# A change to a kernel

A Trainium2 kernel in raw Bass for eight cores. Each change is traced through the code before it is run; then its result is given, and at the end why.

## The inputs

From the reference program:

~~~python
kernel_name = 'mk_dlrm_tower_d1_rec_r8_9a5cf5'
~~~

The reference program's inputs, by name, type and shape, before any split over the cores:

~~~text
dense_ctx: float32 [512, 16]
ids: int32 [512, 48]
tbl_0: float32 [125000, 32]
tbl_1: float32 [1250, 32]
tbl_2: float32 [1000, 32]
tbl_3: float32 [1000, 32]
tbl_4: float32 [125000, 32]
tbl_5: float32 [1250, 32]
tbl_6: float32 [1250, 32]
tbl_7: float32 [1250, 32]
tbl_8: float32 [1250, 32]
tbl_9: float32 [12500, 32]
tbl_10: float32 [1000, 32]
tbl_11: float32 [1250, 32]
tbl_12: float32 [1250, 32]
tbl_13: float32 [1250, 32]
tbl_14: float32 [1000, 32]
tbl_15: float32 [12500, 32]
tbl_16: float32 [12500, 32]
tbl_17: float32 [125000, 32]
tbl_18: float32 [1000, 32]
tbl_19: float32 [12500, 32]
tbl_20: float32 [125000, 32]
tbl_21: float32 [125000, 32]
tbl_22: float32 [12500, 32]
tbl_23: float32 [1250, 32]
tbl_24: float32 [1000, 32]
tbl_25: float32 [1000, 32]
tbl_26: float32 [1000, 32]
tbl_27: float32 [12500, 32]
tbl_28: float32 [1000, 32]
tbl_29: float32 [12500, 32]
tbl_30: float32 [1250, 32]
tbl_31: float32 [125000, 32]
tbl_32: float32 [1250, 32]
tbl_33: float32 [12500, 32]
tbl_34: float32 [1250, 32]
tbl_35: float32 [1000, 32]
tbl_36: float32 [1250, 32]
tbl_37: float32 [12500, 32]
tbl_38: float32 [1250, 32]
tbl_39: float32 [1250, 32]
tbl_40: float32 [1000, 32]
tbl_41: float32 [1000, 32]
tbl_42: float32 [12500, 32]
tbl_43: float32 [1000, 32]
tbl_44: float32 [12500, 32]
tbl_45: float32 [1000, 32]
tbl_46: float32 [1250, 32]
tbl_47: float32 [1000, 32]
W_top1: float32 [208, 512]
b_top1: float32 [512]
W_top2: float32 [512, 256]
b_top2: float32 [256]
W_top3: float32 [256, 1]
L0_rec_W0: float32 [2304, 128]
L0_rec_b0: float32 [128]
L0_rec_W1: float32 [3072, 128]
L0_rec_b1: float32 [128]
~~~

## The kernel

This version passes the check below. Parts that the changes do not touch are left out, as marked.

~~~python
from collections import namedtuple
from contextlib import ExitStack
import numpy as np
import concourse.bass as bass
from concourse import mybir
F32 = mybir.dt.float32
F32R = mybir.dt.float32r
F16 = mybir.dt.float16
I32 = mybir.dt.int32
ALU = mybir.AluOpType
ACT = mybir.ActivationFunctionType
AX_X = mybir.AxisListType.X
CORES = 8
NF, K = 48, 32
BATCH = 512 // CORES
C0, HID = 128, 64
N = 512
TB = N // K
TILES = BATCH // TB
NB = 6
NG = 16
NJ1 = HID // NG
NFB = NF // NB
HALF = N // 2
N1, N2, ND = 512, 256, 16
M1, M2 = N1 // 128, N2 // 128
N_BIAS = 2 + M1 + 2 * M2
O_ROW = 64
LANES0 = O_ROW + NF
X0_ROWS = [slice(0, NF), slice(O_ROW, LANES0)]
SPARE = [slice(NF, O_ROW), slice(LANES0, 128)]
GATHERS0 = TB // 2
QUARTER = HALF // 2
FPG = 128 // TB
GATHERS = NF // FPG
RIDING = len(range(0, 2 * GATHERS0, FPG))
IDS = GATHERS0 + (TILES - 1) * GATHERS - RIDING
XLO = 64
XROWS = XLO + NF
# ... lines 40 to 51 left out
     [0, 1, 2, 3, 4, 5, 12, 14, 17, 30, 31, 32, 33, 38, 40, 41]],
    [[10, 11, 12, 13, 14, 15, 16, 17, 28, 29, 34, 35, 40, 41, 46, 47],
     [4, 5, 24, 25, 26, 27, 30, 31, 32, 33, 36, 37, 38, 39, 42, 43]],
    [[6, 7, 8, 9, 10, 11, 22, 23, 24, 25, 26, 27, 28, 29, 46, 47],
     [0, 1, 2, 3, 4, 5, 36, 37, 38, 39, 40, 41, 42, 43, 44, 45]],
]
NI0 = (NB, 4)
CH0, CH1 = sum(NI0), NB * NJ1
SEL_A1, SEL_A0, SEL_B = 0, NJ1, NJ1 + 2
RAW_A0 = NJ1 * NG
RAW_B = RAW_A0 + 2 * 128
RAW = RAW_B + NB * NFB
W1_LOADS = [slice(0, 2), slice(2, NJ1)]
# ... lines 65 to 76 stand in the diff
        (1, 2, 0, None, 1, 4, 1), (1, 2, 1, None, 1, 4, 1), (1, 2, 2, None, 1, 4, 1), (1, 2, 3, None, 1, 4, 1),
        (1, 3, 0, None, 1, 4, 1), (1, 3, 1, None, 2, 2, 2), (1, 3, 2, None, 1, 4, 1), (1, 3, 3, None, 2, 3, 1),
    ]
    return [Step(q, *p) for q, p in enumerate(plan)]
# ... lines 81 to 88 stand in the diff
GATHER_AFTER = (2, 3, 3, 6, 8, 9, 10, 11, 12)
assert GATHERS_FIRST + len(GATHER_AFTER) == (TILES - 2) * GATHERS
SPLIT_LOTS = [[slice(lot.start, lot.stop - min(s.F for s in STEPS if (s.layer, s.j) == (layer, j)))
               for j, lot in enumerate(lots)] for layer, lots in enumerate(W_LOTS)]
def find(layer, tile, j, half=None):
    return next(s for s in STEPS if (s.layer, s.tile, s.j) == (layer, tile, j) and s.half in (None, half))
def before(kind, q):
    return sum({"D": s.D, "P": s.P, "F": s.F}[kind] for s in STEPS[:max(q, 0)])
def steps_with(kind, q):
    return sum({"D": s.D, "P": s.P}[kind] > 0 for s in STEPS[:max(q + 1, 0)])
def lots_of(count):
# ... lines 100 to 119 stand in the diff
SPLIT_K_IN = {t: find(0, t, 1).q + 3 for t in range(1, TILES)}
SPLIT_X_AFTER = {t: (find(1, 0, 0, 0) if t == 1 else STEPS[find(0, t, 0).q - 3]) for t in range(1, TILES)}
def pair_lanes():
    rows = np.full((2, CH0, 128), -1)
    done = set()
    for j in range(2):
        for i in range(NI0[j]):
            for big_f in range(len(COVER)):
                for lane, g in enumerate(COVER[big_f][j]):
                    f = NB * big_f + i
                    if (min(f, g), max(f, g)) in done:
                        continue
                    done.add((min(f, g), max(f, g)))
                    rows[0, NB * j + i, NFB * lane + big_f] = f * NF + g
                    if f != g:
                        rows[1, NB * j + i, NFB * lane + big_f] = g * NF + f
    assert len(done) == NF * (NF + 1) // 2
    return rows
def selections():
    a0 = np.zeros((128, 2, 128), np.float32)
    a1 = np.zeros((128, NJ1, NG), np.float32)
    b = np.zeros((128, NB, NFB), np.float32)
    for lane in range(128):
        big_g, big_f = divmod(lane, NFB)
        for j in range(2):
            g = COVER[big_f][j][big_g]
            a0[[g, XLO + g], j, lane] = 1
    for big_g in range(NG):
        for j in range(NJ1):
            a1[[NJ1 * big_g + j, HID + NJ1 * big_g + j], j, big_g] = 1
    for big_f in range(NFB):
        for i in range(NB):
            b[[NB * big_f + i, O_ROW + NB * big_f + i], i, big_f] = 1
    return np.concatenate([part.reshape(128, -1) for part in (a1, a0, b)], axis=1).astype(np.float16)
def tower_kernel(nc, tables, ids, select, w0_pairs, bias_w1, dense_t, wt1, wt2, y):
# ... lines 155 to 162 stand in the diff
        rows = sb("rows", [128, IDS], I32)
        x0 = sb("x0", [128, HALF], F32)
        gathered = sb("gathered", [128, TILES - 1, GATHERS * K], F32)
        x_raw = sb("x_raw", [NF, 2, N], F32)
        x_dram = [nc.dram_tensor(f"x_{t}", (GATHERS, FPG, TB, K), F32, kind="Internal").ap() for t in range(TILES)]
        x_stack = sb("x_stack", [128, 2, N], F32R)
        k_stack = sb("k_stack", [128, 2, N], F32R)
        sel = sb("sel", [128, SEL_B, 128], F32R)
        B = sb("B", [128, B_SLOTS, NB, N], F32)
        at = (nc.sbuf_base + 31) // 32 * 32
        c_p = sb("c_p", [128, DEPTH, P_MOST * N], F32)
        lo_p = nc.alloc_sbuf_tensor_at("lo_p", [128, DEPTH, P_MOST * N], F32R, offset=at)
        c_f = sb("c_f", [128, DEPTH, F_MOST * N], F32)
        hi_p = sb("hi_p", [128, DEPTH, P_MOST * N], F32R)
        hi_d = sb("hi_d", [128, DEPTH, D_MOST * N], F32R)
        lo_d = sb("lo_d", [128, DEPTH, D_MOST * N], F32R)
# ... lines 179 to 181 left out
        w_full = [sb("w0_full", [128, CH0, C0], F32),
                  bias_and_w1[:, N_BIAS:].rearrange("p (c n) -> p c n", n=C0)]
        w_hi = [sb("w0_hi", [128, CH0, C0], F32R), sb("w1_hi", [128, CH1, C0], F32R)]
        w_lo = [sb("w0_lo", [128, CH0, C0], F32R), sb("w1_lo", [128, CH1, C0], F32R)]
        r1 = sb("r1", [128, N], F32)
        s0 = sb("s0", [128, BATCH], F32)
        s1 = sb("s1", [128, BATCH], F32)
        wt1_sb = w_full[0][:].rearrange("p c n -> p (c n)")[:, 0:2 * N1].rearrange("p (c n) -> p c n", c=2)
        wt2_sb = sb("wt2_sb", [128, M1, N2], F32)
        h1 = sb("h1", [128, M1, BATCH], F32)
        h2 = sb("h2", [128, M2, BATCH], F32)
        y_sb = sb("y_sb", [1, BATCH], F32)
# ... lines 194 to 209 stand in the diff
            if s.layer and s.tile == TILES - 1:
                return [(z[:, 0:HALF], slice(half * HALF, (half + 1) * HALF)) for half, z in enumerate((z0[1], z0[0]))]
            if s.layer:
                return [(z1[:, c:c + n], slice(0, n))]
# ... lines 214 to 220 stand in the diff
        w1_in = [sem(f"w1_in_{lot}") for lot in range(len(W1_LOADS))]
        mlp_in = sem("mlp_in")
# ... lines 223 to 231 stand in the diff
        x_hi = sem("x_hi")
        x_lo = sem("x_lo")
        x_raw_out = [sem(f"x_raw_out_{t}") for t in range(TILES)]
# ... lines 235 to 241 stand in the diff
        w_hi_ready = [sem("w0_hi_ready"), sem("w1_hi_ready")]
        w_lo_ready = [sem("w0_lo_ready"), sem("w1_lo_ready")]
        A_ready = sem("A_ready")
        prod_d = sem("prod_d")
        prod_p = sem("prod_p")
        prod_f = sem("prod_f")
        hi_d_ready = sem("hi_d_ready")
        hi_p_ready = sem("hi_p_ready")
        lo_d_ready = sem("lo_d_ready")
        lo_p_ready = sem("lo_p_ready")
        used_f = sem("used_f")
        used_d = sem("used_d")
        used_p = sem("used_p")
# ... lines 255 to 263 left out
        h2_psum = sem("h2_psum")
        h2_ready = [sem("h2_ready_act"), sem("h2_ready_dve")]
        y_psum = sem("y_psum")
        y_ready = sem("y_ready")
        y_out = sem("y_out")
        block = ctx.enter_context(nc.Block())
        def relus_before(tile, half=None):
            return (half or 0) if tile == 0 else tile + 1
        def wait_summed(eng, s):
            assert s.P or s.D
            if s.P:
                eng.wait_ge(used_p, steps_with("P", s.q))
# ... lines 276 to 289 stand in the diff
            sp.dma_start(sel_raw, select).then_inc(sel_in, 16)
            sp.dma_start(pairs_raw, w0_pairs.rearrange("p (h s l) -> p h s l", h=2, s=CH0)).then_inc(w0_in, 16)
            def load_w1(n):
                lot = W1_LOADS[n]
                here = slice(N_BIAS + lot.start * NB * C0 if n else 0, N_BIAS + lot.stop * NB * C0)
                sp.dma_start(bias_and_w1[:, here], bias_w1[:, here]).then_inc(w1_in[n], 16)
            sp.wait_ge(x0_in[0], 16 * (GATHERS0 // 2))
            load_w1(0)
            def send_x(t):
                first = RIDING if t == 1 else 0
                if t == 1:
                    sp.wait_ge(x0_in[1], 16 * (GATHERS0 // 2))
                    for e, lanes in enumerate(SPARE):
                        sp.dma_start(x_dram[t][0:RIDING].rearrange("j f b k -> (j f) b k")
                                     .rearrange("(g e) b k -> e b g k", e=2)[e],
                                     x0[lanes, :].rearrange("p (g k) -> p g k", k=K)).then_inc(x_raw_out[t], 16)
                sp.wait_ge(gather_done[t], 16 * (GATHERS - first))
                sp.dma_start(x_dram[t][first:].rearrange("j f b k -> (f b) j k"),
                             gathered[:, t - 1, first * K:].rearrange("p (j k) -> p j k", k=K)
# ... lines 309 to 314 left out
            def load_B(t, p):
                lo, hi = B_PARTS[p]
                if t >= B_SLOTS:
                    sp.wait_ge(prod_f, before("F", find(1, t - B_SLOTS, NJ1 - 1).q + 1))
                sp.dma_start(B[:, t % B_SLOTS, lo:hi, :], x_dram[t].rearrange("j f b k -> (j f) (b k)")
                             .rearrange("(o F i) n -> o F i n", i=NB, o=1)[:, :, lo:hi, :]
                             .to_broadcast([NG, NFB, hi - lo, N])).then_inc(B_in[t][p], 16)
            def place(t):
# ... lines 323 to 325 left out
                load_B(t, 1)
            place(1)
            load_w1(1)
            sp.wait_ge(zeroed, 2)
            sp.dma_start(s0[0:ND, :], dense_t).then_inc(dense_in, 16)
            sp.dma_start(wt2_sb[:], wt2.rearrange("(c p) n -> p c n", p=128)).then_inc(mlp_in, 16)
            for t in range(2, TILES):
                place(t)
            sp.wait_ge(used_f, find(0, TILES - 1, 1).q + 1)
            sp.dma_start(wt1_sb, wt1.rearrange("(c p) n -> p c n", p=128)).then_inc(mlp_in, 16)
            sp.wait_ge(y_ready, 1)
            sp.dma_start(y, y_sb[:]).then_inc(y_out, 16)
# ... lines 338 to 347 stand in the diff
            for g in range(GATHERS0):
                pool.indirect_dma_start(x0[:, g * K:(g + 1) * K], None, tables,
                                        bass.IndirectOffsetOnAxis(rows[:, g:g + 1], 0)
                                        ).then_inc(x0_in[g // (GATHERS0 // 2)], 16)
            def gather(t, j):
                at = GATHERS0 + (t - 1) * GATHERS + j - RIDING
                pool.indirect_dma_start(gathered[:, t - 1, j * K:(j + 1) * K], None, tables,
                                        bass.IndirectOffsetOnAxis(rows[:, at:at + 1], 0)
                                        ).then_inc(gather_done[t], 16)
            def lo_parts(s):
                for lot in lots_of(s.P):
                    pool.wait_ge(hi_p_ready, before("P", s.q) + lot.stop)
                    pool.tensor_tensor(part(lo_p, s, s.P)[:, lot, :], part(c_p, s, s.P)[:, lot, :],
                                       part(hi_p, s, s.P)[:, lot, :].bitcast(F32),
                                       ALU.subtract).then_inc(lo_p_ready, lot.stop - lot.start)
            def split_x(t):
                pool.wait_ge(lo_p_ready, before("P", SPLIT_X_AFTER[t].q + 1))
                pool.wait_ge(x_hi, t)
                pool.tensor_tensor(x_stack[XLO:XROWS, t % 2, :], x_raw[:, t % 2, :],
                                   x_stack[0:NF, t % 2, :].bitcast(F32), ALU.subtract).then_inc(x_lo, 1)
# ... lines 368 to 371 left out
            for _ in range(GATHERS_FIRST):
                gather(*later.pop(0))
            for s in STEPS:
                if s.P:
# ... lines 376 to 379 left out
                for _ in range(GATHER_AFTER.count(s.q)):
                    gather(*later.pop(0))
        @block.scalar
        def _(act):
            act.wait_ge(sel_in, 16)
            act.activation(sel[:, SEL_A1:SEL_A0, :].rearrange("p j (g f) -> p (j g) f", f=NFB),
                           sel_raw[:, 0:RAW_A0].rearrange("p (c o) -> p c o", o=1)
                           .to_broadcast([128, RAW_A0, NFB]), ACT.Copy).then_inc(sel_ready, 1)
            act.activation(sel[:, SEL_A0:SEL_B, :], sel_raw[:, RAW_A0:RAW_B].rearrange("p (s l) -> p s l", s=2),
                           ACT.Copy).then_inc(sel_ready, 1)
            def hi_weights(layer, j):
                lot = SPLIT_LOTS[layer][j]
                if layer:
                    act.wait_ge(w1_in[j // 2], 16)
                else:
# ... lines 395 to 412 stand in the diff
                if t >= 3:
                    act.wait_ge(A_ready, find(0, t - 2, 1).q + 1)
                act.activation(x_stack[0:NF, t % 2, :], x_raw[:, t % 2, :], ACT.Copy).then_inc(x_hi, 1)
            def hi_parts_d(s):
                n = cols(s)[1]
                if s.D:
                    wait_d_free(act, s)
                for d in range(s.D):
                    g = before("D", s.q) + d
# ... lines 422 to 429 stand in the diff
                    act.wait_ge(prod_p, before("P", s.q) + made.stop)
                    act.activation(part(hi_p, s, s.P)[:, lot, :], part(c_p, s, s.P)[:, lot, :],
                                   ACT.Copy).then_inc(hi_p_ready, lot.stop - lot.start)
            def relu_0(t, half=None):
                last = find(0, t, len(NI0) - 1, half)
                c, n = cols(last)
                wait_summed(act, last)
                if t >= 2:
                    act.wait_ge(A_ready, find(1, t - 2, NJ1 - 1).q + 1)
                z = sums_of(last)[0][0]
                act.activation(k_stack[0:HID, t % 2, c:c + n], z[0:HID], ACT.Relu,
                               bias=biases[0:HID, 0:1]).then_inc(k_hi, 1)
                act.wait_ge(k_hi, relus_before(t, half) + 1)
                act.activation(z, z, ACT.Relu, bias=biases[:, 0:1]).then_inc(relu0, 1)
            def relu_1(t, half=None):
                if half == 0:
                    act.wait_ge(half_summed, 1)
                else:
                    wait_summed(act, find(1, t, NJ1 - 1))
                if t:
                    act.wait_ge(sum1, t)
                sums, at = sums_of(find(1, t, NJ1 - 1))[half or 0]
                act.activation(r1[:, at], sums, ACT.Relu, bias=biases[:, 1:2]).then_inc(relu1, 1)
# ... lines 453 to 462 stand in the diff
                if s == find(0, 0, 0, 1):
                    relu_0(0, 0)
                if s == find(1, 0, 0, 1):
                    hi_weights(1, 2)
                if s == find(1, 0, 1, 1):
                    hi_weights(1, 3)
                if s == find(1, 0, 0, 0):
                    relu_0(0, 1)
                for t in range(TILES - 1):
                    if s.q == RELU_1_AFTER[t]:
                        relu_1(t)
            for s in STEPS:
                hi_parts_d(s)
                if s.P:
# ... lines 477 to 487 left out
            for m in range(0, M1, 2):
                act.wait_ge(h1_psum, m + 1)
                act.activation(h1[:, m, :], h1_banks[m][:, 0:BATCH], ACT.Relu,
                               bias=biases[:, 2 + m:3 + m]).then_inc(h1_ready[0], 1)
            act.wait_ge(h2_psum, 1)
            act.activation(h2[:, 0, :], h2_banks[0][:, 0:BATCH], ACT.Relu,
                           bias=biases[:, 2 + M1:3 + M1]).then_inc(h2_ready[0], 1)
            act.wait_ge(y_psum, 1)
            act.activation(y_sb[:], y_bank[0:1, 0:BATCH], ACT.Copy).then_inc(y_ready, 1)
        @block.vector
        def _(dve):
            dve.memset(x_stack[32:64].bitcast(F32), 0.0).then_inc(zeroed, 1)
            dve.memset(s0[0:HID, :], 0.0).then_inc(zeroed, 1)
            def sum_w0(j):
                lot = W_LOTS[0][j]
                dve.wait_ge(w0_in, 16)
                dve.tensor_tensor(w_full[0][:, lot, :], pairs_raw[:, 0, lot, :], pairs_raw[:, 1, lot, :],
                                  ALU.add).then_inc(w0_summed, 1)
            def lo_weights(layer, j):
                lot = SPLIT_LOTS[layer][j]
                if not layer:
                    dve.wait_ge(w0_summed, j + 1)
# ... lines 510 to 524 stand in the diff
                        dve.wait_ge(B_in[s.tile][p], 16)
# ... lines 526 to 554 stand in the diff
                if s == STEPS[0]:
# ... lines 556 to 563 stand in the diff
                    wait_d_free(dve, s)
                for d in range(s.D):
                    g = before("D", s.q) + d
                    dve.wait_ge(hi_d_ready, g + 1)
                    dve.tensor_tensor(part(lo_d, s, s.D)[:, d, :], c_d[g % 2][:, 0:n],
                                      part(hi_d, s, s.D)[:, d, :].bitcast(F32), ALU.subtract).then_inc(lo_d_ready, 1)
            def split_k(t, half=None):
                last = find(0, t, len(NI0) - 1, half)
                c, n = cols(last)
                dve.wait_ge(relu0, relus_before(t, half) + 1)
                dve.tensor_tensor(k_stack[HID:, t % 2, c:c + n], sums_of(last)[0][0][0:HID],
                                  k_stack[0:HID, t % 2, c:c + n].bitcast(F32),
                                  ALU.subtract).then_inc(k_lo, 1)
            def sum_0(t, half=None):
                last = find(0, t, len(NI0) - 1, half)
                c, n = cols(last)
                dve.wait_ge(relu0, relus_before(t, half) + 1)
                dve.tensor_reduce(s0[HID:, t * TB + c // K:t * TB + (c + n) // K],
                                  sums_of(last)[0][0][HID:].rearrange("p (b k) -> p b k", k=K),
                                  AX_X, ALU.add).then_inc(sum0, 1)
            def sum_1(t, half=None):
                first, n = (0, N) if half is None else (half * HALF, HALF)
                dve.wait_ge(relu1, t + (half or 0) + 1)
                dve.tensor_reduce(s1[:, t * TB + first // K:t * TB + (first + n) // K],
                                  r1[:, first:first + n].rearrange("p (b k) -> p b k", k=K),
                                  AX_X, ALU.add).then_inc(sum1, 1)
            dve.wait_ge(sel_in, 16)
            dve.tensor_copy(sel_b0.rearrange("p s (g f) -> p s g f", f=NFB),
                            sel_raw[:, RAW_B:].rearrange("p (s o f) -> p s o f", s=NB, o=1)
                            .to_broadcast([128, NB, NG, NFB])).then_inc(sel_b0_ready, 1)
# ... lines 594 to 597 left out
            def after(s):
                if s == find(0, 0, 1, 1):
                    split_k(0, 0)
                    sum_0(0, 0)
                if s == find(1, 0, 1, 0):
                    split_k(0, 1)
                if s == find(1, 0, 0, 1):
                    sum_0(0, 1)
                for t in range(TILES - 1):
                    if s.q == RELU_1_AFTER[t] + 1:
                        sum_1(t)
                if s.layer and s.j == 0 and 0 < s.tile < TILES - 1:
                    sum_0(s.tile)
                if s.q == SPLIT_K_IN[TILES - 1]:
# ... lines 612 to 619 stand in the diff
                    lo_weights(1, 1)
                if s == find(1, 0, 1, 1):
                    lo_weights(1, 2)
                if s == find(0, 1, 0):
                    lo_weights(1, 3)
                lo_parts_d(s)
                after(s)
            sum_1(TILES - 1, 0)
            sum_1(TILES - 1, 1)
            dve.wait_ge(mlp_in, 16 * 2)
            for m in range(1, M1, 2):
                dve.wait_ge(h1_psum, m + 1)
                dve.tensor_scalar(h1[:, m, :], h1_banks[m][:, 0:BATCH], biases[:, 2 + m:3 + m], 0.0,
                                  ALU.add, ALU.max).then_inc(h1_ready[1], 1)
            dve.wait_ge(h2_psum, 2)
            dve.tensor_scalar(h2[:, 1, :], h2_banks[1][:, 0:BATCH], biases[:, 3 + M1:4 + M1], 0.0,
# ... lines 636 to 691 stand in the diff
                rounds = [[sums] for sums in sums_of(s)] if s == STEPS[-1] else [sums_of(s)]
                def add(sums, weight, products, start=False, stop=False):
                    for z, at in sums:
                        last = pe.matmul(z, weight, products[:, at], start=start, stop=stop)
# ... lines 696 to 709 stand in the diff
                            (0, s.P, hi_p, lo_p, lo_p_ready, before("P", s.q), used_p)):
                        for i in range(count):
                            pe.wait_ge(ready, n_before + i + 1)
                            w = NB * s.j + first + i
                            ends = i == count - 1
                            add(sums, hi_of[:, w, :], part(hi, s, count)[:, i, :])
                            add(sums, hi_of[:, w, :], part(lo, s, count)[:, i, :])
                            last = add(sums, lo_of[:, w, :], part(hi, s, count)[:, i, :],
                                       stop=closes(s) and ends and (first == 0 or not s.P))
                            if ends and used_up:
                                last.then_inc(used, 1)
                            between()
                    if not used_up:
                        last.then_inc(half_summed, 1)
            def h1_of_s0(m):
                pe.matmul(h1_banks[m][:, 0:BATCH], wt1_sb[:, 0, m * 128:(m + 1) * 128], s0[:], start=True, stop=False)
            def start_mlp():
                pe.wait_ge(sum0, relus_before(TILES))
                pe.wait_ge(zeroed, 2)
                pe.wait_ge(dense_in, 16)
                pe.wait_ge(mlp_in, 16 * 2)
                pe.wait_ge(relu0, relus_before(TILES))
                pe.wait_ge(relu1, TILES - 1)
# ... lines 733 to 760 stand in the diff
                        pe.wait_ge(k_lo, relus_before(TILES))
# ... lines 762 to 774 stand in the diff
                chunks(s, between)
            start_mlp()
            pe.wait_ge(relu1, TILES)
            h1_of_s0(M1 - 1)
            pe.wait_ge(sum1, TILES + 1)
            for m in range(M1):
                pe.matmul(h1_banks[m][:, 0:BATCH], wt1_sb[:, 1, m * 128:(m + 1) * 128], s1[:], start=False,
                          stop=True).then_inc(h1_psum, 1)
            pe.wait_ge(lo_d_ready, before("D", len(STEPS)))
            pe.wait_ge(prod_f, before("F", len(STEPS)))
            for c in range(M1):
                pe.wait_ge(h1_ready[c % 2], c // 2 + 1)
                for m in range(M2):
                    last = pe.matmul(h2_banks[m][:, 0:BATCH], wt2_sb[:, c, m * 128:(m + 1) * 128], h1[:, c, :],
                                     start=c == 0, stop=c == M1 - 1)
                    if c == M1 - 1:
                        last.then_inc(h2_psum, 1)
            for m in range(M2):
                pe.wait_ge(h2_ready[m], 1)
                last = pe.matmul(y_bank[0:1, 0:BATCH], wt3_sb[:, m:m + 1], h2[:, m, :], start=m == 0, stop=m == M2 - 1)
            last.then_inc(y_psum, 1)
def kernel(**inputs):
    import concourse.bacc as _bacc
    from concourse.bass_utils import run_bass_kernel_spmd as _run
    tables = [np.asarray(inputs[f"tbl_{f}"]) for f in range(NF)]
    sizes = [t.shape[0] for t in tables]
    starts = np.concatenate([[0], np.cumsum(sizes)[:-1]]).astype(np.int32)
    def by_lane(a):
        quarters = a[:TB].reshape(2, 2, GATHERS0 // 2, NF).transpose(1, 3, 0, 2).reshape(2, NF, GATHERS0)
        riding = a[TB:2 * TB, :RIDING * FPG].reshape(TB, GATHERS0, 2).transpose(2, 0, 1)
        first = np.concatenate([quarters[0], riding[0], quarters[1], riding[1]])
        rest = a[TB:].reshape(TILES - 1, TB, GATHERS, FPG).transpose(3, 1, 0, 2).reshape(128, -1)
        return np.concatenate([first, rest[:, RIDING:]], axis=1)
# ... lines 808 to 810 left out
    w1 = np.asarray(inputs["L0_rec_W1"]).reshape(NFB, NB, NG, NJ1, C0)
    wt1 = np.asarray(inputs["W_top1"])
    nz = HID + C0
    arrays = {
        "tables": np.concatenate(tables),
        "select": selections(),
# ... lines 817 to 828 left out
    bases = by_lane(np.broadcast_to(starts, (BATCH, NF)))
    per_core = []
    for core in range(CORES):
        own = slice(core * BATCH, (core + 1) * BATCH)
# ... lines 833 to 836 left out
    for name, a in {**arrays, **per_core[0]}.items():
        args[name] = nc.dram_tensor(name, a.shape, mybir.dt.from_np(a.dtype), kind="ExternalInput").ap()
# ... lines 839 to 842 left out
~~~

## The check

Each version is built for the chip and then run in the instruction-level simulator with its race detector on. The run must end, and the outputs must be finite and agree with the reference within bounds. A version can fail by a data race, a semaphore race, a deadlock, NaN or inf, wrong values, a read of memory that it has not written, or a refusal by the build. The simulator fills memory that was never written with NaN and refuses most reads of bytes that still belong to an earlier tile. The race detector takes semaphore waits and drains, with what follows from them, as order. Queue order serves between TensorE's matmuls and transposes, except in the row-tile case below; on another engine it does not order a compute instruction's write after an earlier compute instruction's read, whatever the distance. It also counts as data races, when nothing orders them, two engines on one PSUM bank and 32-partition quadrant, reads included; two matmuls from different row tiles of one tiling mode into one bank and quadrant; and two Pool instructions in which different Q7 cores both read or both write the same 16 partitions, the cores being counted from each operand's start partition. A wait on an engine's compute instruction covers its earlier compute instructions. Most reads of SBUF or PSUM bytes last written under another tensor's name are refused, padding included.

## Change 1, to the kernel above

~~~diff
--- before.py
+++ after.py
@@ -65,12 +65,13 @@
 W_LOTS = [[slice(0, NB), slice(NB, CH0)], [slice(NB * j, NB * (j + 1)) for j in range(NJ1)]]
 B_PARTS = [(0, 3), (3, NB)]
 WARM_UP = 14
-B0_PAIRS = (1, 2, 0)
+WARM_UP_BETWEEN = 8
+B0_LOTS = (slice(4, NB), slice(0, 4))
 Step = namedtuple("Step", "q layer tile j half D P F")
 def make_steps():
     plan = [
-        (0, 0, 0, 0, 2, 0, 4), (0, 0, 1, 0, 0, 2, 2), (0, 0, 0, 1, 2, 2, 2), (0, 0, 1, 1, 1, 1, 2),
-        (1, 0, 0, 0, 2, 2, 2), (1, 0, 1, 0, 1, 2, 3), (1, 0, 0, 1, 1, 1, 4), (1, 0, 1, 1, 0, 2, 4),
+        (0, 0, 0, 0, 1, 2, 3), (0, 0, 1, 0, 0, 2, 2), (0, 0, 0, 1, 1, 2, 3), (0, 0, 1, 1, 1, 1, 2),
+        (1, 0, 0, 0, 1, 2, 3), (1, 0, 1, 0, 1, 2, 3), (1, 0, 0, 1, 1, 2, 3), (1, 0, 1, 1, 1, 2, 3),
         (0, 1, 0, None, 1, 3, 2), (0, 1, 1, None, 1, 1, 2), (1, 0, 2, None, 1, 3, 2), (1, 0, 3, None, 2, 2, 2),
         (0, 2, 0, None, 1, 3, 2), (0, 2, 1, None, 1, 2, 1), (1, 1, 0, None, 1, 4, 1), (1, 1, 1, None, 2, 2, 2),
         (1, 1, 2, None, 2, 3, 1), (1, 1, 3, None, 0, 4, 2), (0, 3, 0, None, 2, 3, 1), (0, 3, 1, None, 0, 3, 1),
@@ -81,8 +82,7 @@
 STEPS = make_steps()
 for _s in STEPS:
     assert _s.F >= 1 and _s.D + _s.P + _s.F == (NB if _s.layer else NI0[_s.j])
-assert not STEPS[0].P
-D_MOST, P_MOST, F_MOST = 2, 4, 2
+D_MOST, P_MOST, F_MOST = 2, 4, 3
 DEPTH = 3
 B_SLOTS = 3
 GATHERS_FIRST = 3
@@ -100,20 +100,23 @@
     return [slice(i, min(i + 2, count)) for i in range(0, count, 2)]
 def product_lots(s):
     return lots_of(s.P) if s.P == P_MOST else [slice(0, s.P)]
+def f_lots(s):
+    return [slice(s.F - 2, s.F), slice(0, s.F - 2)] if s == STEPS[0] else [slice(0, s.F)]
 def cols(s):
     return (0, N) if s.half is None else (s.half * HALF, HALF)
+def frees(q):
+    return q - (DEPTH if STEPS[q].half is None else 2 * DEPTH)
 def closes(s):
     return s.j == (NJ1 - 1 if s.layer else len(NI0) - 1)
 A_DEPTH = 3
-MAKE = {s.q: (s.q - A_DEPTH, 0) for s in STEPS}
-MAKE[find(0, 0, 1, 1).q] = (0, 2)
-MAKE[find(1, 0, 0, 0).q] = (find(0, 0, 0, 1).q, 5)
+MAKE = {s.q: (s.q - A_DEPTH, 0) for s in STEPS[find(1, 0, 0, 0).q:]}
+MAKE[find(1, 0, 0, 0).q] = (find(0, 0, 1, 1).q, 2)
 MAKE[find(1, 0, 0, 1).q] = (find(1, 0, 0, 0).q, 5)
 MAKE[find(0, 1, 0).q] = (find(1, 0, 0, 1).q, 2)
 for _t in range(1, TILES):
     for _s in (find(0, _t, 0), find(1, _t, 0)):
         MAKE[_s.q] = max(MAKE[_s.q], (_s.q - A_DEPTH, 4))
-for _s in STEPS[A_DEPTH + 1:]:
+for _s in STEPS[find(1, 0, 1, 0).q:]:
     MAKE[_s.q] = max(MAKE[_s.q], MAKE[_s.q - 1])
 RELU_0_AFTER = {t: find(0, t, 1).q + 2 for t in range(1, TILES)}
 RELU_1_AFTER = [find(1, t, NJ1 - 1).q + 2 for t in range(TILES - 1)]
@@ -155,8 +158,8 @@
     with ExitStack() as ctx:
         def sb(name, shape, dt):
             return ctx.enter_context(nc.sbuf_tensor(name, shape, dt))
-        def bank(name):
-            return ctx.enter_context(nc.psum_tensor(name, [128, N], F32))
+        def bank_pair(name):
+            return ctx.enter_context(nc.psum_tensor(name, [128, 2 * N], F32))
         def sem(name):
             return ctx.enter_context(nc.semaphore(name))
         ids_and_bases = sb("ids_and_bases", [128, 2, IDS], I32)
@@ -194,16 +197,21 @@
         flat_p = c_p[:].rearrange("p a n -> p (a n)")
         sel_raw = flat_p[:, 0:RAW // 2].bitcast(F16)
         pairs_raw = flat_p[:, RAW // 2:RAW // 2 + 2 * CH0 * C0].rearrange("p (h s l) -> p h s l", h=2, s=CH0)
-        x0_parts = hi_p[:, 0, 0:2 * HALF].rearrange("p (h n) -> p h n", h=2)
-        sel_b0 = hi_p[:, 0, 2 * HALF:2 * HALF + NB * 128].rearrange("p (s l) -> p s l", s=NB)
-        z0 = [bank("z0_even"), bank("z0_odd")]
-        z1 = bank("z1")
-        A = [bank(f"A_{i}") for i in range(A_DEPTH)]
-        c_d = [bank("c_d_even"), bank("c_d_odd")]
-        b_banks = [A[2], z0[1], z1]
+        sel_b0 = hi_d[:, DEPTH - 1, 0:NB * 128].rearrange("p (s l) -> p s l", s=NB)
+        a_01 = bank_pair("A_0_1")
+        a_z = bank_pair("A_2_z1")
+        z_c_even = bank_pair("z0_c_d_even")
+        z_c_odd = bank_pair("z0_c_d_odd")
+        A = [a_01[:, 0:N], a_01[:, N:], a_z[:, 0:N]]
+        z1 = a_z[:, N:]
+        z0 = [pair[:, 0:N] for pair in (z_c_even, z_c_odd)]
+        c_d = [pair[:, N:] for pair in (z_c_even, z_c_odd)]
+        first_banks = [[a_01, z_c_even], [a_z, z_c_odd]]
+        def A_of(q):
+            return A[(q - A_DEPTH - 1) % A_DEPTH]
         last = STEPS[-1].q
-        h1_banks = [A[(last - 1) % A_DEPTH], A[(last - 2) % A_DEPTH], z1, z0[1]]
-        h2_banks = [A[last % A_DEPTH], c_d[0]]
+        h1_banks = [A_of(last - 1), A_of(last - 2), z1, z0[1]]
+        h2_banks = [A_of(last), c_d[0]]
         y_bank = c_d[1]
         def sums_of(s):
             c, n = cols(s)
@@ -214,7 +222,10 @@
             return [(z0[s.half if s.tile == 0 else (s.tile + 1) % 2][:, c:c + n], slice(0, n))]
         def part(buffer, s, count, depth=DEPTH):
             n = cols(s)[1]
-            return buffer[:, s.q % depth, 0:count * n].rearrange("p (c n) -> p c n", n=n)
+            at = 0 if s.half is None else s.q // depth % 2 * (buffer.shape[2] // 2)
+            return buffer[:, s.q % depth, at:at + count * n].rearrange("p (c n) -> p c n", n=n)
+        def spread(ap):
+            return ap.rearrange("p c (e n) -> p c e n", e=2)
         ids_in = sem("ids_in")
         sel_in = sem("sel_in")
         w0_in = sem("w0_in")
@@ -223,9 +234,6 @@
         dense_in = sem("dense_in")
         rows_ready = sem("rows_ready")
         x0_in = [sem(f"x0_in_{half}") for half in range(2)]
-        x0_hi = sem("x0_hi")
-        x0_lo = sem("x0_lo")
-        first_rows = sem("first_rows")
         b0_psum = sem("b0_psum")
         b0_ready = sem("b0_ready")
         gather_done = [sem(f"gather_done_{t}") for t in range(TILES)]
@@ -235,7 +243,6 @@
         x_in = [sem(f"x_in_{t}") for t in range(TILES)]
         B_in = [[sem(f"B_in_{t}_{p}") for p in range(len(B_PARTS))] for t in range(TILES)]
         zeroed = sem("zeroed")
-        x0_zeroed = sem("x0_zeroed")
         sel_b0_ready = sem("sel_b0_ready")
         sel_ready = sem("sel_ready")
         w0_summed = sem("w0_summed")
@@ -276,14 +283,14 @@
             else:
                 eng.wait_ge(used_d, steps_with("D", s.q))
         def wait_f_free(eng, s):
-            if s.q >= DEPTH:
-                eng.wait_ge(used_f, s.q - DEPTH + 1)
+            if frees(s.q) >= 0:
+                eng.wait_ge(used_f, frees(s.q) + 1)
         def wait_d_free(eng, s):
-            if steps_with("D", s.q - DEPTH):
-                eng.wait_ge(used_d, steps_with("D", s.q - DEPTH))
+            if steps_with("D", frees(s.q)):
+                eng.wait_ge(used_d, steps_with("D", frees(s.q)))
         def wait_p_free(eng, s):
-            if steps_with("P", s.q - DEPTH):
-                eng.wait_ge(used_p, steps_with("P", s.q - DEPTH))
+            if steps_with("P", frees(s.q)):
+                eng.wait_ge(used_p, steps_with("P", frees(s.q)))
         @block.sync
         def _(sp):
             sp.dma_start(ids_and_bases[:], ids.rearrange("p (h i) -> p h i", h=2)).then_inc(ids_in, 16)
@@ -338,10 +345,6 @@
             sp.wait_ge(y_out, 16)
         @block.gpsimd
         def _(pool):
-            pool.memset(x0_parts[0:O_ROW, :, :].bitcast(F32), 0.0).then_inc(x0_zeroed, 1)
-            pool.wait_ge(x0_zeroed, 1)
-            pool.memset(x0_parts[O_ROW:, :, 0:QUARTER].bitcast(F32), 0.0).then_inc(x0_zeroed, 1)
-            pool.wait_ge(x0_zeroed, 2)
             pool.wait_ge(ids_in, 16)
             pool.tensor_tensor(rows[:], ids_and_bases[:, 0, :], ids_and_bases[:, 1, :], ALU.add).then_inc(rows_ready, 1)
             pool.wait_ge(rows_ready, 1)
@@ -395,18 +398,13 @@
                     act.wait_ge(w0_summed, j + 1)
                 act.activation(w_hi[layer][:, lot, :], w_full[layer][:, lot, :],
                                ACT.Copy).then_inc(w_hi_ready[layer], 1)
-            def x0_hi_part():
-                act.wait_ge(x0_zeroed, 1)
-                act.wait_ge(x0_in[1], 16 * (GATHERS0 // 2))
-                for e, rows_of in enumerate(X0_ROWS):
-                    act.activation(x0_parts[rows_of, 0, e * QUARTER:(e + 1) * QUARTER], x0[rows_of, QUARTER:HALF],
-                                   ACT.Copy).then_inc(x0_hi, 1)
             def copy_b0(half):
-                for place, pair in enumerate(B0_PAIRS):
-                    n = half * (NB // 2) + place
-                    act.wait_ge(b0_psum, n + 1)
-                    act.activation(B[:, 0, 2 * pair:2 * pair + 2, half * HALF:(half + 1) * HALF],
-                                   b_banks[n % 3][:].rearrange("p (i n) -> p i n", i=2), ACT.Copy).then_inc(b0_ready, 1)
+                for place, lot in enumerate(B0_LOTS):
+                    count = lot.stop - lot.start
+                    act.wait_ge(*((b0_psum, half + 1) if place else (A_ready, 2 * half + 2)))
+                    act.activation(B[:, 0, lot, half * HALF:(half + 1) * HALF].rearrange("p i (e n) -> p e i n", e=2),
+                                   first_banks[half][place][:].rearrange("p (e i n) -> p e i n", e=2, n=QUARTER)
+                                   [:, :, 0:count, :], ACT.Copy).then_inc(b0_ready, 1)
             def split_x(t):
                 act.wait_ge(x_in[t], 16)
                 act.wait_ge(zeroed, 1)
@@ -422,8 +420,6 @@
                     act.wait_ge(prod_d, g + 1)
                     act.activation(part(hi_d, s, s.D)[:, d, :], c_d[g % 2][:, 0:n], ACT.Copy).then_inc(hi_d_ready, 1)
             def hi_parts_p(s):
-                if s.q == DEPTH:
-                    act.wait_ge(A_ready, find(0, 0, 1, 1).q + 1)
                 wait_p_free(act, s)
                 for lot in lots_of(s.P):
                     made = next(made for made in product_lots(s) if made.stop >= lot.stop)
@@ -453,10 +449,9 @@
             hi_weights(0, 0)
             hi_weights(0, 1)
             copy_b0(0)
-            x0_hi_part()
+            copy_b0(1)
             def after(s):
                 if s == find(0, 0, 0, 0):
-                    copy_b0(1)
                     hi_weights(1, 0)
                 if s == find(0, 0, 1, 0):
                     hi_weights(1, 1)
@@ -510,15 +505,9 @@
                 dve.wait_ge(w_hi_ready[layer], j + 1)
                 dve.tensor_tensor(w_lo[layer][:, lot, :], w_full[layer][:, lot, :], w_hi[layer][:, lot, :].bitcast(F32),
                                   ALU.subtract).then_inc(w_lo_ready[layer], 1)
-            def x0_lo_part():
-                for e, rows_of in enumerate(X0_ROWS):
-                    dve.wait_ge(x0_hi, e + 1)
-                    here = slice(e * QUARTER, (e + 1) * QUARTER)
-                    dve.tensor_tensor(x0_parts[rows_of, 1, here], x0[rows_of, QUARTER:HALF],
-                                      x0_parts[rows_of, 0, here].bitcast(F32), ALU.subtract).then_inc(x0_lo, 1)
             def wait_B(s, upto):
                 if s.tile == 0:
-                    dve.wait_ge(b0_ready, NB if s.layer else ((s.half or 0) + 1) * (NB // 2))
+                    dve.wait_ge(b0_ready, 4 if s.layer else 2 * (s.half or 0) + 2)
                     return
                 for p, (lo, hi) in enumerate(B_PARTS):
                     if upto > lo:
@@ -526,29 +515,38 @@
             def products(s):
                 c, n = cols(s)
                 dve.wait_ge(A_ready, s.q + 1)
-                a = A[s.q % A_DEPTH][:, 0:n]
-                wide = a.rearrange("p (o n) -> p o n", o=1)
+                if s.q <= A_DEPTH:
+                    a = first_banks[s.half][0][:].rearrange("p (o e n) -> p o e n", o=1, e=2)
+                    a = a[:, :, :, (2 + s.j) * QUARTER:(3 + s.j) * QUARTER]
+                else:
+                    a = A_of(s.q)[:, 0:n].rearrange("p (o e n) -> p o e n", o=1, e=2)
+                def product(out, chunks_of_B):
+                    count = chunks_of_B.stop - chunks_of_B.start
+                    return dve.tensor_tensor(spread(out), spread(B[:, s.tile % B_SLOTS, chunks_of_B, c:c + n]),
+                                             a.to_broadcast([128, count, 2, n // 2]), ALU.mult)
+                def products_f():
+                    first = s.D + s.P
+                    for place, lot in enumerate(f_lots(s)):
+                        if s == STEPS[0]:
+                            dve.wait_ge(b0_ready, place + 1)
+                        product(part(c_f, s, s.F)[:, lot, :], slice(first + lot.start, first + lot.stop)
+                                ).then_inc(prod_f, lot.stop - lot.start)
                 if s == STEPS[0]:
-                    for place, lot in enumerate(lots_of(s.F)):
-                        dve.wait_ge(b0_ready, place + 1)
-                        dve.tensor_tensor(part(c_f, s, s.F)[:, lot, :],
-                                          B[:, 0, s.D + lot.start:s.D + lot.stop, c:c + n],
-                                          wide.to_broadcast([128, lot.stop - lot.start, n]),
-                                          ALU.mult).then_inc(prod_f, lot.stop - lot.start)
+                    products_f()
                 for d in range(s.D):
                     g = before("D", s.q) + d
                     wait_B(s, s.P + d + 1)
                     if g >= 2:
                         dve.wait_ge(lo_d_ready, g - 1)
-                    dve.tensor_tensor(c_d[g % 2][:, 0:n], B[:, s.tile % B_SLOTS, s.P + d, c:c + n], a,
-                                      ALU.mult).then_inc(prod_d, 1)
+                    if g == 1:
+                        dve.wait_ge(b0_ready, 4)
+                    product(c_d[g % 2][:, 0:n].rearrange("p (o n) -> p o n", o=1), slice(s.P + d, s.P + d + 1)
+                            ).then_inc(prod_d, 1)
                 if s.P:
                     wait_B(s, s.P)
                     wait_p_free(dve, s)
                     for lot in product_lots(s):
-                        count = lot.stop - lot.start
-                        dve.tensor_tensor(part(c_p, s, s.P)[:, lot, :], B[:, s.tile % B_SLOTS, lot, c:c + n],
-                                          wide.to_broadcast([128, count, n]), ALU.mult).then_inc(prod_p, count)
+                        product(part(c_p, s, s.P)[:, lot, :], lot).then_inc(prod_p, lot.stop - lot.start)
                 for t in SPLIT_K_IN:
                     if s.q == SPLIT_K_IN[t]:
                         split_k(t)
@@ -556,8 +554,7 @@
                     return
                 wait_B(s, s.D + s.P + s.F)
                 wait_f_free(dve, s)
-                dve.tensor_tensor(part(c_f, s, s.F), B[:, s.tile % B_SLOTS, s.D + s.P:s.D + s.P + s.F, c:c + n],
-                                  wide.to_broadcast([128, s.F, n]), ALU.mult).then_inc(prod_f, s.F)
+                products_f()
             def lo_parts_d(s):
                 n = cols(s)[1]
                 if s.D:
@@ -612,8 +609,6 @@
                     sum_0(TILES - 1)
             for s in STEPS:
                 products(s)
-                if s == STEPS[0]:
-                    x0_lo_part()
                 if s == STEPS[1]:
                     lo_weights(1, 0)
                 if s == STEPS[2]:
@@ -636,56 +631,30 @@
                               ALU.add, ALU.max).then_inc(h2_ready[1], 1)
         @block.tensor
         def _(pe):
-            def from_x0(out, which):
-                matrix = sel[0:LANES0, which, :] if which < SEL_B else sel_b0[0:LANES0, which - SEL_B, :]
-                for h in range(2):
-                    last = pe.matmul(out, matrix, x0_parts[0:LANES0, h, :], start=h == 0, stop=h == 1)
-                return last
-            def select_first(chosen):
-                for e, row in enumerate((0, O_ROW)):
-                    here = slice(row, row + NF)
-                    for out, which, signal in chosen:
-                        matrix = sel[here, which, :] if which < SEL_B else sel_b0[here, which - SEL_B, :]
-                        last = pe.matmul(out[:, e * QUARTER:(e + 1) * QUARTER], matrix.bitcast(F32),
-                                         x0[here, 0:QUARTER], start=True, stop=True)
-                        if e and signal:
-                            last.then_inc(signal, 1)
-                    if not e:
-                        last.then_inc(first_rows, 1)
-                        rows_done[0] += 1
-                        pe.wait_ge(first_rows, rows_done[0])
-            rows_done = [0]
-            def first_pair(place):
-                out = b_banks[place]
-                return [(out[:, i * HALF:(i + 1) * HALF], SEL_B + 2 * B0_PAIRS[place] + i, b0_psum if i else None)
-                        for i in range(2)]
-            def first_A(s):
-                return (A[s.q][:, 0:HALF], SEL_A0 + s.j, A_ready)
+            def select(half):
+                pe.wait_ge(x0_in[half], 16 * (GATHERS0 // 2))
+                for n in (4, 5, 6, 7, 0, 1, 2, 3):
+                    for e, row in enumerate((0, O_ROW)):
+                        here = slice(row, row + NF)
+                        matrix = sel_b0[here, n, :] if n < NB else sel[here, SEL_A0 + n - NB, :]
+                        at = e * N + n % 4 * QUARTER
+                        last = pe.matmul(first_banks[half][n < 4][:, at:at + QUARTER], matrix.bitcast(F32),
+                                         x0[here, half * QUARTER:(half + 1) * QUARTER], start=True, stop=True)
+                    if n == NB + 1:
+                        last.then_inc(A_ready, 2)
+                last.then_inc(b0_psum, 1)
             def make_A(s):
-                if s.q >= A_DEPTH:
-                    pe.wait_ge(prod_f, before("F", s.q - A_DEPTH + 1))
-                if s.q == A_DEPTH:
-                    pe.wait_ge(prod_d, STEPS[0].D)
-                out = A[s.q % A_DEPTH]
+                pe.wait_ge(prod_f, before("F", s.q - A_DEPTH + 1))
+                out = A_of(s.q)
                 c, n = cols(s)
                 if s.layer:
                     pe.wait_ge(k_lo, relus_before(s.tile, s.half if s.tile == 0 and s.half is not None else 1) + 1)
                     pe.matmul(out[:, 0:n], sel[:, SEL_A1 + s.j, :], k_stack[:, s.tile % 2, c:c + n],
                               start=True, stop=True).then_inc(A_ready, 1)
-                elif s.tile == 0:
-                    pe.wait_ge(x0_lo, 2)
-                    from_x0(out[:, 0:n], SEL_A0 + s.j).then_inc(A_ready, 1)
                 else:
                     pe.wait_ge(x_lo, s.tile)
                     pe.matmul(out[:], sel[0:XROWS, SEL_A0 + s.j, :], x_stack[0:XROWS, s.tile % 2, :],
                               start=True, stop=True).then_inc(A_ready, 1)
-            def make_b0():
-                pe.wait_ge(x0_lo, 2)
-                for place, pair in enumerate(B0_PAIRS):
-                    pe.wait_ge(b0_ready, place + 1)
-                    for i in range(2):
-                        last = from_x0(b_banks[place][:, i * HALF:(i + 1) * HALF], SEL_B + 2 * pair + i)
-                    last.then_inc(b0_psum, 1)
             def chunks(s, between):
                 w_of, hi_of, lo_of = w_full[s.layer], w_hi[s.layer], w_lo[s.layer]
                 opens = s.j == 0 and not (s.layer and s.half == 1)
@@ -696,14 +665,16 @@
                     return last
                 for sums in rounds:
                     used_up = sums is rounds[-1]
-                    for f in range(s.F):
-                        made = lots_of(s.F)[f // 2].stop if s == STEPS[0] else s.F
+                    made = 0
+                    for lot in f_lots(s):
+                        made += lot.stop - lot.start
                         pe.wait_ge(prod_f, before("F", s.q) + made)
-                        last = add(sums, w_of[:, NB * s.j + s.D + s.P + f, :], part(c_f, s, s.F)[:, f, :],
-                                   start=opens and f == 0)
-                        if used_up and f == s.F - 1:
-                            last.then_inc(used_f, 1)
-                        between()
+                        for f in range(lot.start, lot.stop):
+                            last = add(sums, w_of[:, NB * s.j + s.D + s.P + f, :], part(c_f, s, s.F)[:, f, :],
+                                       start=opens and f == f_lots(s)[0].start)
+                            if used_up and made == s.F and f == lot.stop - 1:
+                                last.then_inc(used_f, 1)
+                            between()
                     pe.wait_ge(w_lo_ready[s.layer], s.j + 1)
                     for first, count, hi, lo, ready, n_before, used in (
                             (s.P, s.D, hi_d, lo_d, lo_d_ready, before("D", s.q), used_d),
@@ -733,28 +704,28 @@
                 pe.wait_ge(prod_f, before("F", len(STEPS) - 1))
                 for m in range(M1 - 1):
                     h1_of_s0(m)
+            def warm_up(bank, count):
+                for _ in range(count):
+                    pe.matmul(bank, sel[:, 0, :], sel[:, 0:N // 128, :].rearrange("p s l -> p (s l)"),
+                              start=True, stop=True)
             pe.wait_ge(sel_ready, 1)
-            for _ in range(WARM_UP):
-                pe.matmul(A[0][:], sel[:, 0, :], sel[:, 0:N // 128, :].rearrange("p s l -> p (s l)"),
-                          start=True, stop=True)
+            warm_up(A[0], WARM_UP)
             pe.wait_ge(sel_ready, 2)
             pe.wait_ge(sel_b0_ready, 1)
-            pe.wait_ge(x0_zeroed, 2)
-            pe.wait_ge(x0_in[0], 16 * (GATHERS0 // 2))
-            select_first([first_A(STEPS[0])] + first_pair(0))
-            select_first(first_pair(1))
-            select_first(first_pair(2) + [first_A(STEPS[1])])
+            select(0)
+            warm_up(A[2], WARM_UP_BETWEEN)
+            select(1)
             for s in STEPS:
                 if s.layer == 0 and s.j == 0:
                     if s.tile:
                         held = 1 if s.tile == 1 else relus_before(s.tile - 1)
                         pe.wait_ge(k_lo, held)
                         pe.wait_ge(sum0, held)
-                    elif s.half:
-                        pe.wait_ge(b0_ready, NB)
+                    else:
+                        pe.wait_ge(b0_ready, 2 * s.half + 2)
                 if s.layer and s.j == 0 and s.half != 1:
                     if s.tile == 0:
-                        pe.wait_ge(b0_ready, NB)
+                        pe.wait_ge(b0_ready, 4)
                     elif s.tile < TILES - 1:
                         pe.wait_ge(relu1, s.tile)
                     else:
@@ -762,13 +733,8 @@
                         pe.wait_ge(sum0, relus_before(TILES))
                 done = [0]
                 def between():
-                    if (s.q, done[0]) == (0, 1):
-                        make_b0()
-                    if (s.q, done[0]) == (0, 2):
-                        pe.wait_ge(b0_ready, NB // 2 + 1)
-                        make_A(STEPS[2])
                     for target in STEPS:
-                        if target.q >= A_DEPTH and MAKE[target.q] == (s.q, done[0]):
+                        if target.q > A_DEPTH and MAKE[target.q] == (s.q, done[0]):
                             make_A(target)
                     done[0] += 1
                 between()
~~~

### Trace

**1. The hunks, in order.**
- Constants: `WARM_UP_BETWEEN` and `B0_LOTS` arrive. Steps 0 to 7 get new D/P/F, and step 0 now has P=2.
- `F_MOST` becomes 3, so `c_f` grows. The assert on step 0's P goes.
- `f_lots`, `frees` and a new `MAKE` start arrive.
- PSUM becomes four two-bank tensors holding `A`, `z1`, `z0` and `c_d`. `A_of` is new.
- `sel_b0` moves from `hi_p` to `hi_d` slot 2. `x0_parts` and its semaphores go.
- `part` gives half steps two places per slot, and the free waits follow `frees`.
- Pool memsets, `x0_hi_part`, `x0_lo_part` and the `hi_parts_p` guard go.
- `copy_b0`, `wait_B`, `products`, `chunks`, the PE first selection and `between` are rewritten.

**2. Counts and space.** D+P+F is 6, 4, 6, 4, then 6 four times, matching `NI0=(6,4)` and `NB`. In half steps, `c_f` half-slots hold 768 columns and F=3 needs 3·256=768. `c_p` has 1024 against 512, `hi_d` 512 against 256.

SBUF bytes per partition:
- `B` 36864, `c_p` 24576, `c_f` 18432, `hi_p` 24576, `hi_d`+`lo_d` 24576: 129024.
- `x_raw`, `x_stack`, `k_stack` 12288; `sel` 3072; `gathered` 2304; `x0` 1024: 147712.
- Layer-0 weights 15360; layer-1 weights 36864 plus 40 of biases: 199976.
- `r1`, `s0`, `s1`, `wt2_sb`, `h1`, `h2`, `y_sb` 8448; ids and rows 288: 208712.

The limit is about 208 KiB. `lo_p` sits on `c_p`. Lines 179-181 are left out; about 4,100 bytes remain for padding. PSUM is 4·2 = 8 banks.

**3. Do row tiles meet in one bank?** `select` uses rows 0:48 and 64:112. Its address is `at = e * N + n % 4 * QUARTER`: row block 0 writes columns 0..511, row block 64 writes 512..1023. Those are different banks of each pair for every n. `warm_up(A[2], ...)` uses all 128 rows, another tiling mode, ahead of `select(1)` on the same queue. No pair of tiles from one mode shares a bank.

**4. Does the layout agree?** In `by_lane`, bag h·8+e·4+g sits in block e, gather h·4+g, so half h reads `x0` columns h·128..h·128+127. For n=4..7 the places are 0,128,256,384 of `first_banks[half][0]`: B chunks 4, 5 then A for j=0,1. `products` takes `(2 + s.j) * QUARTER` in each bank. For n=0..3 index `True` picks the second pair, chunks 0..3. `copy_b0` maps `p (e i n)` to B's `(e n)`. All shapes match; the first selection is now one fp32 product instead of a split pair.

**5. ACT and DVE on the same banks?** ACT copies chunks 4,5 from `a_01` after `A_ready` 2, while DVE step 0 is released at `A_ready` 1. Before DVE's first read, however, stands `dve.wait_ge(b0_ready, place + 1)`. Lot 0 is chunks 4,5 with `b0_ready` 1, so the copy has ended; lot 1 is chunk 3 with `b0_ready` 2. The D product then writes `c_d[0]`, the second bank of `z_c_even`, after `wait_B` asks 2.

Step 2 waits `A_ready` 3 and then, in its D product, `b0_ready` 4. Only after that does it touch `a_z` or write `c_d[1]`. No collision there.

**6. When does PE reuse those banks?** `z0[0]` is opened after `b0_ready` 2, `z0[1]` after 4. Steps 2 and 3 also read the `z1` bank through `a_z`. PE first writes `z1` at step 4, after a `prod_f` wait for step 4, later on DVE than those reads.

`make_A`: q=4 uses `A[0]` and waits `prod_f` 5, steps 0 and 1 over. q=5 uses `A[1]`, wait 8. q=6 uses `A[2]`, wait 10, steps 2 and 3 over. q=7 uses `A[0]`, wait 13, step 4 over. F is the last read of A in each of these steps except step 0, which is covered by step 1's.

**7. Step 0 now writes `c_p` slot 0, where `sel_raw` and `pairs_raw` lie.** DVE queue order does not order this write after its own earlier reads. DVE's copy of `sel_raw` raises `sel_b0_ready`; PE waits for it and for `sel_ready` 2 before `A_ready`. `hi_weights(0, j)` on ACT waits `w0_summed` up to 2, before `copy_b0(0)` raises `b0_ready`, on which DVE waits. Thus both DVE's and ACT's reads are ordered before the write. Steps 1 and 3, also over `pairs_raw`, come later.

**8. `sel_b0` in `hi_d` slot 2.** It covers columns 0:768. Its first overwrites are ACT's at step 2 (0:256) and step 5 (512:768). ACT itself waited `b0_psum` 2 in `copy_b0(1)`, raised by the last matmul of `select(1)`. PE has finished reading it. The guard removed from `hi_parts_p` protected `hi_p`, which no longer has an alias.

**9. Slot reuse.** q=0..2 use half-slot 0, q=3..5 half-slot 1, q=6,7 half-slot 0. `frees(6)=0`, `frees(7)=1`: exactly the earlier users. q=8 is a full step, slot 2, users 2 and 5; `frees(8)=5` covers both, since PE counts rise in order. q=9 waits 6, covering 0 and 3. A middle full step waits q−3 as before.

**10. Can the chain stick?** `MAKE[4]` and `MAKE[5]` are (3,2), `MAKE[6]` and `MAKE[7]` are (4,5). At (3,2) PE waits `k_lo` 1, from `split_k(0, 0)` after DVE step 3. That needs `relu_0(0, 0)` after ACT step 2 and PE step 1 complete: all ahead of PE's stop. At (4,5) it waits `k_lo` 2, after DVE step 5, whose A was made at (3,2); `relu_0(0, 1)` follows ACT step 4 and needs PE step 3, already over. DVE step 6 waits for `used_f` 1 only. `copy_b0(1)` needs only `select(1)`, before any chunk. Lines 477-487, with some ACT calls, are left out.

**11. PE chunks of step 0.** Lots are 1:3 then 0:1. The wait is `prod_f` 2, weights 4 and 5, `start` on f=1; then wait 3, weight 3, and `used_f` rises once. D uses weight 2, P weights 0,1. `A_ready` totals 4 after both selections, so later `q + 1` waits hold.

**12. Operands.** The product patterns have three free dimensions, and only A comes from PSUM. ACT reads across two banks, which the Trainium skill's advanced-details page allows. Tail banks `A_of(last-1)`, `A_of(last-2)`, `A_of(last)` are distinct modulo 3, with the same waits.

**13. Weighing.** No fault stands. The riskiest new access is DVE and ACT sharing `a_01`, closed by `dve.wait_ge(b0_ready, place + 1)`; next is step 0's `c_p` write, closed through `w0_summed` and `b0_ready`. The forecast is a pass, with remaining doubt over unseen lines and the builder's view of four-dimensional patterns.

Verdict before the run: it passes the check (chance of passing: 85 in 100).

### Result

The version passed the check.

## Why change 1 passed

A near version failed with a data race:

~~~text
PsumBankConflict: PSUM bank conflict (core 0): Activation READ(A_0_1) and the earlier PE WRITE(A_0_1) both use PSUM bank 0, partitions 0-31, and nothing orders them: the earlier instruction is PE instruction #21 and engine Activation is only synchronized with PE instructions through #18.
Prior Instruction I-1034 :  PE Matmult out=[dt.float32@A_0_1_set+384:[[1024, 128], [1, 128]]] in=[dt.float32@x0_set:[[256, 48], [1, 128]], dt.float32@sel_set+640:[[768, 48], [1, 128]]] start_tensor_calc=True stop_tensor_calc=True tile_size=(64, 128) tile_position=(0, 0) 
[cut]
~~~

From that version to this one:

~~~diff
--- before.py
+++ after.py
@@ -402,5 +402,5 @@
                 for place, lot in enumerate(B0_LOTS):
                     count = lot.stop - lot.start
-                    act.wait_ge(b0_psum, 2 * half + place + 1)
+                    act.wait_ge(*((b0_psum, half + 1) if place else (A_ready, 2 * half + 2)))
                     act.activation(B[:, 0, lot, half * HALF:(half + 1) * HALF].rearrange("p i (e n) -> p e i n", e=2),
                                    first_banks[half][place][:].rearrange("p (e i n) -> p e i n", e=2, n=QUARTER)
@@ -641,8 +641,7 @@
                         last = pe.matmul(first_banks[half][n < 4][:, at:at + QUARTER], matrix.bitcast(F32),
                                          x0[here, half * QUARTER:(half + 1) * QUARTER], start=True, stop=True)
-                    if n in (NB - 1, 3):
-                        last.then_inc(b0_psum, 1)
-                    elif n >= NB:
-                        last.then_inc(A_ready, 1)
+                    if n == NB + 1:
+                        last.then_inc(A_ready, 2)
+                last.then_inc(b0_psum, 1)
             def make_A(s):
                 pe.wait_ge(prod_f, before("F", s.q - A_DEPTH + 1))
~~~

The place that could most easily have broken is ACT's copy of chunks 4 and 5 out of `a_01` while PE is still filling that pair. `select(0)` writes n = 4, 5, 6, 7 into `a_01`: two chunks of B, then A for both j. Each n puts one matmul in each bank of the pair, so the banks are free of PE only after n = 7. Now `if n == NB + 1: last.then_inc(A_ready, 2)` fires on the last of those eight, and ACT waits `(A_ready, 2 * half + 2)`, that is 2, then 4 for the other half.

In the near version ACT waited `b0_psum` 1, raised at n = 5. Fourteen warm-up matmuls and four more make 18, the point through which the message calls Activation synchronized. Instruction #21 is n = 7, e = 0: output column 3·128 = 384, as printed, and `sel` offset 640 = (4 + 1)·128.

The deciding rule comes from the message and the PSUM skill page: two engines on one bank and quadrant collide even at disjoint columns when nothing orders them, so where the later matmuls into the bank do not wait for the reader, as n = 6 and 7 here, its wait must cover the bank's last writer. The page describes this as a real hardware error; neither version's chip run is shown (not run).

`b0_psum` follows n = 3, the last write to the other pair.

The trace in hindsight. The forecast was right, but only partly for the deciding reason. Step 5 quotes "after `A_ready` 2" and tests ACT against DVE alone; it never sets ACT's read against PE's n = 6 and 7, and step 13 ranks the DVE pair first.
Step 6 is false: "PE first writes `z1` at step 4". `select(1)` writes that bank earlier, through `a_z`.
Step 10 is false: "DVE step 6 waits for `used_f` 1 only". Among its other waits are `used_p` 1, `used_d` 1 and `A_ready` 7; no cycle follows.
Step 1 is false in "Steps 0 to 7 get new D/P/F": steps 1, 3 and 5 keep theirs, and only 0, 2, 4, 6 and 7 change.
Step 4 is false in "instead of a split pair" for the first half: the removed `select_first` already made it with one fp32 product, and only the second half, through `from_x0`, was a split pair.
The sums recount: 208712 bytes, about 4,100 left. Steps 2 and 10 rested partly on left-out lines; the pass settles those, and the builder's acceptance of the four-dimensional patterns.

To carry over. When several results are packed into one PSUM bank and quadrant and another engine drains some of them while the later matmuls into that bank and quadrant do not wait for the reader, check that its wait covers the last of those matmuls, not the last matmul of the columns it reads.
